# A change to a kernel

A Trainium2 kernel in raw Bass. Each change is traced through the code before it is run; then its result is given, and at the end why.

## The inputs

From the reference program:

~~~python
kernel_name = 'mk_decoder_preln_d1_seqx_r8_c47a27'
~~~

The reference program's inputs, by name, type and shape:

~~~text
x: float32 [4, 256, 256]
ctx_512: float32 [4, 1601, 64]
L0_attn_w_qkv: float32 [768, 256]
L0_attn_b_qkv: float32 [768]
L0_attn_w_out: float32 [256, 256]
L0_attn_b_out: float32 [256]
L0_xattn_Wq: float32 [2048, 256]
L0_xattn_w_kc_q: float32 [16, 128, 192]
L0_xattn_w_kc_kv: float32 [16, 128, 64]
L0_xattn_W_qr: float32 [16, 192, 64]
L0_xattn_W_kr: float32 [16, 64, 64]
L0_xattn_Wo: float32 [256, 2048]
L0_ffn_gate_w: float32 [16, 256]
L0_ffn_w_gate_up: float32 [16, 256, 352]
L0_ffn_w_down: float32 [16, 176, 256]
L0_ffn_shared_gate_up: float32 [256, 704]
L0_ffn_shared_down: float32 [352, 256]
~~~

## The kernel

This version passes the check below. Parts that the changes do not touch are left out, as marked.

~~~python
from contextlib import ExitStack
import numpy as np
import concourse.bass as bass
from concourse import mybir
from concourse.alu_op_type import AluOpType as ALU
B, S, D = 4, 256, 256
L, DC = 1601, 64
H, HK, DQ, R = 16, 128, 192, 64
E, I = 16, 176
P = 128
T = B * S
TT = T // P
KD = D // P
KT = -(-L // P)
LAST = L - (KT - 1) * P
UNITS = 4
G = B * UNITS
C = 4 * S
QT = C // P
CW = 402
NCHUNK = QT * 2
# ... lines 22 to 26 left out
def build(nc, x, ctxk, rope, wqkv, bqk, bvo, wout, wq, wkcq, wqr, wkr, wkckv, wo, gate, ffw, consts, out):
    f32, f32r = mybir.dt.float32, mybir.dt.float32r
    ACT, AX = mybir.ActivationFunctionType, mybir.AxisListType
    es = ExitStack()
    with es:
        def sb(name, shape, dt=f32):
            return es.enter_context(nc.sbuf_tensor(name, shape, dt))
        def sem(name):
            return es.enter_context(nc.semaphore(name))
        x_sb = sb("x_sb", [P, TT, D])
        hT = sb("hT", [P, KD, T])
        A_sb = sb("A_sb", [P, KD, UNITS * 256])
        Bo_sb = sb("Bo_sb", [P, 8, D])
        ident = sb("ident", [P, P])
        rank = sb("rank", [P, TT, E])
        ones64 = sb("ones64", [P, 64])
# ... lines 43 to 49 stand in the diff
        smx = sb("smx", [P, 2, 4, 2])
        big = sb("big", [P, 25088])
        def part(lo, hi, rows=P, **dims):
            a = big[0:rows, lo:hi]
            return a.rearrange("p (a n) -> p a n", **dims) if dims else a
        wq_sb = part(0, 4096, a=H)
        wkcq_sb = part(4096, 7168, a=H)
        qkT = part(7168, 11264, a=4)
        wo_sb = part(7168, 11264, a=H)
        wqkv_sb = part(11264, 12800, a=KD)
        wout_sb = part(12800, 13312, a=KD)
        v_sb = part(13312, 15360, a=TT)
# ... lines 62 to 72 stand in the diff
        accP = big[:, 14336:15360]
        nctx = big[:, 15360:15872]
        est = big[:, 15872:16384]
        corr = big[:, 16384:16896]
# ... lines 77 to 79 left out
        kvn = sb("kvn", [P, 2, KT, DC])
        mxp = sb("mxp", [P, QT, 2])
        mx = sb("mx", [P, QT])
        mrow = sb("mrow", [QT, 2, 2, P], f32r)
        arr = sb("arr", [P, 11264], f32r)
        Q1 = arr[:, 0:2048].rearrange("p (s n) -> p s n", s=2)
        Q2 = arr[:, 2048:4096].rearrange("p (s n) -> p s n", s=2)
        kcat = arr[:, 4096:7424].rearrange("p (s n) -> p s n", s=2)
        khs = arr[:, 7424:10752].rearrange("p (s n) -> p s n", s=2)
# ... lines 89 to 96 left out
        glo = arr[:, 10784:10816]
        wring = big[:, 8192:8192 + 3 * FW].rearrange("p (s n) -> p s n", s=3)
        silu = big[:, 12288:13312].rearrange("p (s n) -> p s n", s=2)
        hsu = big[:, 13312:14336].rearrange("p (s n) -> p s n", s=2)
# ... lines 101 to 107 stand in the diff
            eng.wait_ge(loads[name], 16)
        names = ["x0", "x1", "consts", "wqkv", "bias", "wout", "wkr", "wkckv", "wqr", "gate", "rope"]
        names += [f"wkcq{i}" for i in range(4)] + [f"wq{i}" for i in range(4)] + [f"wo{i}" for i in range(4)]
        for n in names:
# ... lines 112 to 140 stand in the diff
        s_evac = {"act": sem("s_evac_act"), "dve": sem("s_evac_dve")}
        def evacuated(eng, j):
            eng.wait_ge(s_evac[evac_by[j[0]]], done[j])
        s_link = sem("s_link")
# ... lines 145 to 148 left out
        s_smax = sem("s_smax")
        s_probs = sem("s_probs")
        s_const = sem("s_const")
# ... lines 152 to 155 left out
        s_khi = sem("s_khi")
        s_klo = sem("s_klo")
        s_qp = sem("s_qp")
        s_qhi = sem("s_qhi")
        s_qlo = sem("s_qlo")
        s_mch = sem("s_mch")
        s_mrd = sem("s_mrd")
        s_mx = sem("s_mx")
        s_mt = sem("s_mt")
        s_mrow = sem("s_mrow")
        s_mq = sem("s_mq")
        s_sc = sem("s_sc")
        s_exp = sem("s_exp")
        s_pv = sem("s_pv")
        s_addD = sem("s_addD")
        s_addP = sem("s_addP")
        s_acc = sem("s_acc")
        s_ctx = sem("s_ctx")
        s_sum = sem("s_sum")
# ... lines 175 to 179 left out
        s_l3 = sem("s_l3")
# ... lines 181 to 210 left out
        def kgroup(i):
            return range(4 * i, min(4 * i + 4, KT))
# ... lines 213 to 218 left out
        def _(sp):
# ... lines 220 to 241 left out
            sp.wait_ge(s_bank, filled[("S", B - 1)])
# ... lines 243 to 245 left out
            for g in range(-1, G - 1):
                if g >= 0 and g % UNITS == 0 and g // UNITS + 1 < B:
                    sp.wait_ge(s_kraw, g // UNITS + 1)
                    sp.dma_start(kraw[:, :, :], ctxk[g // UNITS + 1]).then_inc(ld_ctx, 16)
                n = g + 1
                sp.wait_ge(s_mrow, n + 1)
                if n >= 2:
                    sp.wait_ge(s_sc, 2 * KT * (n - 1))
                for half in range(2):
                    sp.dma_start(Q2[64 + half:65 + half, n % 2, :].rearrange("o (t q) -> o t q", t=QT).bitcast(f32),
                                 mrow[:, n % 2, half, :].bitcast(f32)).then_inc(s_mq, 16)
            for c in range(NF):
                if c == 0:
                    sp.wait_ge(s_pv, KT * G)
                    sp.wait_ge(s_acc, G)
# ... lines 261 to 264 left out
            for i in range(4):
                sp.wait_ge(s_fin, i + 1)
                sp.dma_start(out[:, 2 * i:2 * i + 2, :], x_sb[:, 2 * i:2 * i + 2, :]).then_inc(s_out, 16)
            sp.wait_ge(s_out, 64)
        @block.tensor
# ... lines 270 to 285 stand in the diff
                if kind in ("LT1", "LT2"):
                    k, half = i % 2, i // 2
                    if j == ("LT1", 0):
# ... lines 289 to 295 stand in the diff
                        arrived(pe, "wqkv")
                    evacuated(pe, ("LT1", 2 * half + 1))
                    for k in range(KD):
                        last = mm(ps[:, bk, :], wqkv_sb[:, k, m * P:(m + 1) * P], hT[:, k, half * 512:half * 512 + 512],
# ... lines 300 to 313 left out
                elif kind == "T":
                    pe.wait_ge(s_probs, i + 1)
# ... lines 316 to 334 left out
                elif kind == "D":
                    if i % 4 == 0:
                        arrived(pe, f"wkcq{i // 4}")
                        arrived(pe, f"wq{i // 4}")
                    for b in range(2):
                        last = mm(ps[0:96, bk, b * D:(b + 1) * D], wkcq_sb[:, i, 96 * b:96 * b + 96], wq_sb[:, i, :],
                                  start=True, stop=True)
# ... lines 342 to 361 stand in the diff
                    arrived(pe, f"wo{i}")
                    for t in range(2):
                        for r in range(2):
                            hh = 4 * i + 2 * r + t
                            last = mm(ps[64 * r:64 * r + 64, bk, t * D:(t + 1) * D], wkckv_sb[:, hh, :], wo_sb[:, hh, :],
                                      start=True, stop=True)
                elif kind == "K":
                    if i == 0:
                        pe.wait_ge(s_rope, 1)
                    last = key_transposes(bk, 0, i)
# ... lines 372 to 448 stand in the diff
                        if g + 1 < G and slot in SLOTS[CHUNKS[kt]]:
                            max_chunk(g + 1, chunks_beside(kt)[SLOTS[CHUNKS[kt]].index(slot)])
                    scores(g, kt, between)
                    if kt == KT - 1 and g + 2 < G:
# ... lines 453 to 466 left out
                    if g + 1 < G and kt == 11:
                        if g:
                            pe.wait_ge(s_rec, g)
                        if g % UNITS == 2 and g // UNITS + 1 < B:
                            pe.wait_ge(s_klo, 4 * (g // UNITS + 1))
# ... lines 472 to 474 left out
            for i in range(4):
                pe.wait_ge(s_norm, UNITS * (i + 1))
                if i == 0:
                    pe.wait_ge(s_exp, 2 * KT * G)
                    pe.wait_ge(s_ctx, G)
                    pe.wait_ge(s_rec, G)
                for t2 in range(2):
                    for p8 in range(8):
                        u, t = divmod(p8, 2)
                        last = mm(ps[:, i, t2 * D:(t2 + 1) * D], ctxn[:, UNITS * i + u, t * S + t2 * P:t * S + (t2 + 1) * P],
                                  Bo_sb[:, p8, :], start=p8 == 0, stop=p8 == 7)
                last.then_inc(s_o2, 1)
            for i in range(4):
# ... lines 488 to 494 stand in the diff
            pe.wait_ge(s_gs, 2)
            pe.wait_ge(s_x2, 4)
            for t in range(TT):
                terms = [(a, w, k) for k in range(KD) for a, w in ((xhi, ghi), (xlo, ghi), (xhi, glo))]
# ... lines 499 to 502 left out
            def up(n):
# ... lines 504 to 510 left out
                for gu in range(2):
# ... lines 512 to 514 left out
                    for m, (w, a, k) in enumerate(terms):
                        at = (k * 2 + gu) * P
# ... lines 517 to 524 left out
                mm(ps[:, 6, :], whi[0:64, c % 2, FW - P:FW], cT[:, tok], start=True, stop=True).then_inc(s_u, 1)
            def down(n):
# ... lines 527 to 529 left out
                at = 2 * KD * P
# ... lines 531 to 549 left out
        def _(act):
            acts = nc.scalar.activation
            chain = [0]
            nc.scalar.preload_act_table_set("natural_log_exp_and_others")
            def link(ins):
                chain[0] += 1
                ins.then_inc(s_alink, 1)
                act.wait_ge(s_alink, chain[0])
            def ln_estimate(n):
# ... lines 559 to 608 stand in the diff
                    act.wait_ge(s_pv, n - 3)
                    g4, kt4 = divmod(n - 4, KT)
                    if kt4 % 2 == 0:
                        act.wait_ge(s_addD, 6 * g4 + releasedD(kt4))
                    else:
                        act.wait_ge(s_addP, 5 * g4 + releasedP(kt4))
                for half in range(2):
                    act.wait_ge(s_sc, 2 * n + half + 1)
                    acts(probs[0:m, n % 4, half * 512:half * 512 + 512], ps[0:m, half, :], ACT.Exp).then_inc(s_exp, 1)
            def query_high(g):
                act.wait_ge(s_qp, g + 1)
                if g >= 2:
                    act.wait_ge(s_sc, 2 * KT * (g - 1))
                for r in range(2):
                    for dup in range(2):
                        last = acts(Q1[64 * dup:64 * dup + 64, g % 2, 512 * r:512 * r + 512], ps[64 * r:64 * r + 64, 4, :], ACT.Copy)
                last.then_inc(s_qhi, 1)
            def key_high(b, i):
                act.wait_ge(s_ktr, 4 * (b - 1) + i + 1)
                if i == 0 and b >= 2:
                    act.wait_ge(s_sc, 2 * KT * UNITS * (b - 1))
                w = len(kgroup(i)) * P
                at = slice(4 * P * i, 4 * P * i + w)
                acts(kcat[0:64, b % 2, at], ps[0:64, 3, 0:w], ACT.Copy).then_inc(s_khi, 1)
                acts(khs[0:64, b % 2, at], ps[0:64, 3, 0:w], ACT.Copy).then_inc(s_khi, 1)
            def read_context(g):
                act.wait_ge(s_pv, KT * (g + 1))
                if g:
                    act.wait_ge(s_norm, g)
                acts(nctx, ps[:, 2, :], ACT.Copy, scale=-1.0).then_inc(s_ctx, 1)
            def estimate(g):
                act.wait_ge(s_sum, g + 1)
                if g:
# ... lines 642 to 649 stand in the diff
                    if kt == 0 and g:
                        read_context(g - 1)
                    if kt == 3 and g:
                        estimate(g - 1)
# ... lines 654 to 661 left out
            for i in range(4):
                k, half = i % 2, i // 2
                act.wait_ge(s_l3, i + 1)
                acts(xhi[:, k, half * 512:half * 512 + 512], ps[:, 4 + i, :], ACT.Copy).then_inc(s_xhi, 1)
            act.wait_ge(s_rsub, 1)
            acts(rt[:, 1, :, :], rt[:, 0, :, :], ACT.Exp).then_inc(s_rexp, 1)
            def weights_high(c):
# ... lines 669 to 671 left out
                acts(whi[:, c % 2, :], wring[:, c % 3, :], ACT.Copy).then_inc(s_whi, 1)
# ... lines 673 to 676 left out
            acts(cT[0:E + 1, :].rearrange("p (b n) -> p b n", b=2), ps[0:E + 1, 6:8, :], ACT.Copy).then_inc(s_cthi, 1)
# ... lines 678 to 689 left out
        def _(pool):
            chain = [0]
            def link(ins):
                chain[0] += 1
                ins.then_inc(s_plink, 1)
                pool.wait_ge(s_plink, chain[0])
# ... lines 696 to 700 left out
            def rotate(b):
# ... lines 702 to 710 left out
                ins = nc.gpsimd.tensor_tensor(kt2[:, :, hd:DC], kraw[:, :, 0:hd], kcos[:, 1, :, hd:DC], ALU.mult)
# ... lines 712 to 737 left out
            for c in range(NF):
                pool.wait_ge(ld_ffw[c % 3], 16 * (c // 3 + 1))
                pool.wait_ge(s_whi, c + 1)
                nc.gpsimd.tensor_tensor(wlo[:, c % 2, 0:FW - P], wring[:, c % 3, 0:FW - P],
                                        whi[:, c % 2, 0:FW - P].bitcast(f32), ALU.subtract).then_inc(s_wlo, 1)
        @block.vector
        def _(dve):
            V = nc.vector
            chain = [0]
            def link(ins):
                chain[0] += 1
                ins.then_inc(s_link, 1)
                dve.wait_ge(s_link, chain[0])
            def layer_norm(n, half):
                for t in range(4):
                    ins = V.bn_stats(stats[:, t, :], x_sb[:, 4 * half + t, :])
                link(ins)
                for t in range(4):
                    ins = V.bn_aggr(mv[:, t, :], stats[:, t, :])
                link(ins)
                V.tensor_scalar(lnw[:, 0, :], mv[:, :, 1], EPS, None, ALU.add).then_inc(s_ln_var, 1)
                dve.wait_ge(s_ln_est, n + 1)
                link(V.tensor_tensor(lnw[:, 3, :], lnw[:, 2, :], lnw[:, 2, :], ALU.mult))
# ... lines 761 to 827 stand in the diff
                    dve.wait_ge(s_const, 1)
                for r in range(2):
                    last = V.tensor_tensor(Q2[0:64, g % 2, 512 * r:512 * r + 512], ps[64 * r:64 * r + 64, 4, :],
                                           Q1[0:64, g % 2, 512 * r:512 * r + 512].bitcast(f32), ALU.subtract)
                last.then_inc(s_qlo, 1)
            def key_low(b, i):
                dve.wait_ge(s_khi, 8 * b + 2 * (i + 1))
                w = len(kgroup(i)) * P
                at = slice(4 * P * i, 4 * P * i + w)
                V.tensor_tensor(kcat[64:128, b % 2, at], ps[0:64, 3, 0:w], kcat[0:64, b % 2, at].bitcast(f32),
                                ALU.subtract).then_inc(s_klo, 1)
            def max_chunk(g, i):
                dve.wait_ge(s_mch, NCHUNK * g + i + 1)
                if i == 0 and g:
                    dve.wait_ge(s_mx, g)
                t, half = divmod(i, 2)
                V.reduce_max(mxp[:, t, half:half + 1], ps[:, 4 + 2 * half:6 + 2 * half, 0:CW], AX.XY).then_inc(s_mrd, 1)
            def reduce_chunks(g):
                dve.wait_ge(s_mrd, NCHUNK * (g + 1))
                if g:
                    dve.wait_ge(s_mt, g)
                V.reduce_max(mx[:, :], mxp[:, :, :], AX.X).then_inc(s_mx, 1)
            def max_rows(g):
                dve.wait_ge(s_mt, g + 1)
                if g >= 2:
                    dve.wait_ge(s_mq, 32 * (g - 1))
                link(V.tensor_scalar(mrow[:, g % 2, 0, :], ps[0:QT, 3, 0:P], -1.0, None, ALU.mult))
                V.scalar_tensor_tensor(out=mrow[:, g % 2, 1, :], in0=ps[0:QT, 3, 0:P], scalar=-1.0,
                                       in1=mrow[:, g % 2, 0, :].bitcast(f32), op0=ALU.mult, op1=ALU.subtract).then_inc(s_mrow, 1)
            def add_even(g, kt):
# ... lines 858 to 860 left out
                dve.wait_ge(s_exp, 2 * n + 2)
                a = accD[:, g % 2, :]
                if kt == 2:
                    if g >= 2:
                        dve.wait_ge(s_sum, g - 1)
                    V.tensor_tensor(a, probs[:, (n - 2) % 4, :], probs[:, n % 4, :], ALU.add).then_inc(s_addD, 1)
                else:
                    dve.wait_ge(s_addD, 6 * g + releasedD(kt) - 1)
                    V.tensor_tensor(a[0:m], a[0:m], probs[0:m, n % 4, :], ALU.add).then_inc(s_addD, 1)
            def combine(g):
# ... lines 871 to 873 left out
                V.tensor_tensor(a, a, accP, ALU.add).then_inc(s_acc, 1)
            def reciprocal_sum(g):
                dve.wait_ge(s_est, g + 1)
                if g:
# ... lines 878 to 889 stand in the diff
                        combine(g - 1)
                    if kt == 4 and g:
                        reciprocal_sum(g - 1)
                    todo = list(chunks_beside(kt)) if g + 1 < G else []
# ... lines 894 to 910 left out
            dve.wait_ge(s_sc, 2 * KT * G)
            V.tensor_copy(ghi, gate_sb[:, :]).then_inc(s_gs, 1)
            dve.wait_ge(s_gs, 1)
            V.tensor_tensor(glo, gate_sb[:, :], ghi.bitcast(f32), ALU.subtract).then_inc(s_gs, 1)
            V.memset(cT.bitcast(f32), 0.0).then_inc(s_c0, 1)
            for half in range(2):
                for i in (2 * half, 2 * half + 1):
                    dve.wait_ge(s_o2, i + 1)
                    xt = x_sb[:, 2 * i:2 * i + 2, :]
                    V.tensor_tensor(xt, xt, ps[:, i, :].rearrange("p (t n) -> p t n", t=2), ALU.add).then_inc(s_x2, 1)
                    dve.wait_ge(s_x2, i + 1)
                layer_norm(4 + half, half)
            for i in range(4):
                k, half = i % 2, i // 2
                at = slice(half * 512, half * 512 + 512)
# ... lines 926 to 971 left out
            for i in range(4):
                xt = x_sb[:, 2 * i:2 * i + 2, :]
# ... lines 974 to 998 left out
def kernel(x, ctx_512, L0_attn_w_qkv, L0_attn_b_qkv, L0_attn_w_out, L0_attn_b_out, L0_xattn_Wq, L0_xattn_w_kc_q,
# ... lines 1000 to 1003 left out
    A = np.asarray
# ... lines 1005 to 1015 left out
    arrays = {
# ... lines 1017 to 1020 left out
        "bqk": A(L0_attn_b_qkv)[:2 * D].reshape(4, P).T,
        "bvo": np.broadcast_to(np.stack([A(L0_attn_b_qkv)[2 * D:], A(L0_attn_b_out)])[None], (P, 2, D)),
        "wout": _rows(A(L0_attn_w_out).T, KD),
# ... lines 1024 to 1030 stand in the diff
        "ffw": np.concatenate([gup, down, sel], axis=2),
        "consts": consts,
    }
    nc = bacc.Bacc("TRN2", target_bir_lowering=False, num_devices=1)
    feeds, args = {}, []
    for name, a in arrays.items():
        a = np.ascontiguousarray(a)
        feeds["in_" + name] = a
        args.append(nc.dram_tensor("in_" + name, a.shape, mybir.dt.from_np(a.dtype), kind="ExternalInput").ap())
# ... lines 1040 to 1043 left out
~~~

## The check

Each version is built for the chip and then run in the instruction-level simulator with its race detector on. The run must end, and the outputs must be finite and agree with the reference within bounds. A version can fail by a data race, a semaphore race, a deadlock, NaN or inf, wrong values, a read of memory that it has not written, or a refusal by the build. The simulator fills memory that was never written with NaN and refuses most reads of bytes that still belong to an earlier tile.

## Change 1, to the kernel above

~~~diff
--- before.py
+++ after.py
@@ -43,7 +43,7 @@
         bqk_sb = sb("bqk_sb", [P, 4])
         bvo_sb = sb("bvo_sb", [P, 2, D])
         gate_sb = sb("gate_sb", [P, KD * E])
-        xn = sb("xn", [P, 4, D])
+        xn = sb("xn", [P, 2, 4, D])
         stats = sb("stats", [P, 4, 6])
         mv = sb("mv", [P, 4, 2])
         lnw = sb("lnw", [P, 5, 4])
@@ -62,11 +62,11 @@
         pr = big[:, 15360:16384].rearrange("p (s q k) -> p s q k", s=2, q=2)
         prT = part(16384, 16896, a=2)
         cxT = big[:, 16896:17920].rearrange("p (s k n) -> p s k n", s=2, k=KD)
-        wkr_sb = part(17920, 18944, R, a=H)
+        wkr_sb = part(17920, 18432, a=H // 2)
         wkckv_sb = part(18944, 19968, HK, a=H)
         wqr_sb = big[0:96, 19968:22016].rearrange("p (h b r) -> p h b r", h=H, b=2)
-        DT = big[0:96, 22016:23040].rearrange("p (s b n) -> p s b n", s=2, b=2)
-        ET = part(23040, 25088, R, a=8)
+        DT = big[0:96, 22016:24064].rearrange("p (s b n) -> p s b n", s=4, b=2)
+        ET = part(24064, 25088, a=4)
         ctxn = part(0, 8192, a=G)
         probs = part(8192, 12288, a=4)
         accD = part(12288, 14336, a=2)
@@ -101,7 +101,7 @@
         hful = big[:, 14336:15360].rearrange("p (s n) -> p s n", s=2)
         rt = big[:, 17000:17000 + 6 * TT * E].rearrange("p (a t e) -> p a t e", a=6, t=TT)
         rs = sb("rs", [P, 6, TT])
-        comb = sb("comb", [P, TT, E + 1])
+        comb = big[:, 18000:18000 + TT * (E + 1)].rearrange("p (t e) -> p t e", t=TT)
         ps = es.enter_context(nc.psum_tensor("ps", [P, 8, 512], f32))
         loads = {}
         def arrived(eng, name):
@@ -112,29 +112,36 @@
             loads[n] = sem("ld_" + n)
         ld_ctx = sem("ld_ctx")
         ld_ffw = [sem(f"ld_ffw{i}") for i in range(3)]
-        def head_jobs(h):
-            return [("D", h), ("E", h)]
-        self_jobs = [("S", 0), ("S", 1), ("T", 0), ("S", 2), ("C", 0), ("T", 1), ("O", 0), ("S", 3), ("C", 1), ("T", 2),
-                     ("O", 1), ("LN2", 0), ("C", 2), ("T", 3), ("O", 2), ("C", 3), ("O", 3), ("LN2", 1)]
-        jobs = [("LN1", 0), ("LN1", 1), ("LT1", 0), ("LT1", 1), ("LT1", 2), ("LT1", 3)]
-        jobs += [("QK", m) for m in range(8)] + [("V", j) for j in range(4)]
-        h = 0
-        for j in self_jobs:
+        early = """LN1.0 LN1.1 LT1.0 LT1.1 QK.0 QK.1 QK.2 QK.3 LT1.2 LT1.3 V.0 S.0 QK.4 S.1 V.1 QK.5 T.0 QK.6 C.0 T.1
+                   QK.7 V.2 O.0 C.1 V.3 D.0 O.1 LN2.0 D.1 D.2 E.0 D.3 K.0 K.1 E.1 K.2 K.3 LT2.0 LT2.1 A.0 A.1 D.4 D.5 QP.0"""
+        late = """D.6 E.2 S.2 D.7 S.3 E.3 T.2 D.8 C.2 T.3 A.2 A.3 O.2 C.3 D.9 D.10 O.3 LN2.1 E.4 D.11 D.12 E.5 LT2.2 LT2.3
+                  A.4 A.5 D.13 D.14 E.6 D.15 W.0 E.7 W.1 A.6 A.7 W.2 W.3"""
+        early, late = ([(a, int(b)) for a, b in (w.split(".") for w in text.split())] for text in (early, late))
+        jobs = list(early)
+        step = 0
+        for n, j in enumerate(late):
             jobs.append(j)
-            if j[0] in "SCTO":
-                jobs += head_jobs(h)
-                h += 1
-                if h % 4 == 0:
-                    jobs.append(("A", h // 4 - 1))
-        assert h == H
-        jobs += [("W", u) for u in range(4)] + [("LT2", i) for i in range(4)] + [("K", i) for i in range(4)]
+            if n >= 2 and step < NCHUNK and j[0] != "LN2":
+                jobs.append(("M", step))
+                step += 1
+                if step == NCHUNK:
+                    jobs.append(("MX", 0))
+            if j == ("LT2", 3):
+                jobs += [("MT", 0), ("MR", 0)]
+            if j == ("D", 14):
+                jobs.append(("QP", 1))
+        OTHER = ("LN1", "LN2", "QP", "M", "MX", "MT", "MR")
         evac_by = {"LT1": "act", "QK": "act", "V": "dve", "S": "act", "T": "act", "C": "dve", "O": "dve", "D": "act",
                    "E": "dve", "A": "dve", "W": "act", "LT2": "act", "K": "dve"}
-        bank_jobs = [j for j in jobs if j[0][:2] != "LN"]
-        bank_of, filled, done = {}, {}, {}
+        bank_jobs = [j for j in jobs if j[0] not in OTHER]
+        bank_of, filled, done, before, user = {}, {}, {}, {}, {}
         count = {"act": 0, "dve": 0}
         for i, j in enumerate(bank_jobs):
-            bank_of[j], filled[j] = i % 8, i + 1
+            bank_of[j] = i % 8 if j in early else i % 3
+            filled[j], before[j] = i + 1, user.get(bank_of[j])
+            user[bank_of[j]] = j
+            if j in early:
+                early_user = dict(user)
             count[evac_by[j[0]]] += 1
             done[j] = count[evac_by[j[0]]]
         s_bank = sem("s_bank")
@@ -270,16 +277,90 @@
         def _(pe):
             mm = nc.tensor.matmul
             def fresh_bank(j):
-                i = filled[j] - 1
-                if i >= 8:
-                    evacuated(pe, bank_jobs[i - 8])
+                if before[j]:
+                    evacuated(pe, before[j])
             def key_transposes(out_bank, b, i):
                 for n, kt in enumerate(kgroup(i)):
                     last = nc.tensor.transpose(ps[0:DC, out_bank, n * P:(n + 1) * P], kvn[:, b % 2, kt, :], ident[:, :])
                 return last
+            def scores(g, kt, between):
+                n, b, m = KT * g + kt, g // UNITS, P if kt < KT - 1 else LAST
+                if kt == 0:
+                    pe.wait_ge(s_qhi, g + 1)
+                    pe.wait_ge(s_qlo, g + 1)
+                for half in range(2):
+                    cols = slice(half * 512, half * 512 + 512)
+                    if n:
+                        pe.wait_ge(s_exp, 2 * n - 1 + half)
+                    mm(ps[0:m, half, :], kcat[:, b % 2, kt * P:kt * P + m], Q1[:, g % 2, cols], start=True, stop=False)
+                    if kt == 0 and half == 0:
+                        pe.wait_ge(s_mq, 32 * (g + 1))
+                    mm(ps[0:m, half, :], khs[:, b % 2, kt * P:kt * P + m], Q2[:, g % 2, cols],
+                       start=False, stop=True).then_inc(s_sc, 1)
+                    between(half)
+            def context(n, between=lambda slot: None):
+                g, kt = n // KT, n % KT
+                m = P if kt < KT - 1 else LAST
+                if kt == 0 and g:
+                    pe.wait_ge(s_ctx, g)
+                for r in range(2):
+                    pe.wait_ge(s_exp, 2 * n + r + 1)
+                    last = mm(ps[64 * r:64 * r + 64, 2, :], kvn[0:m, (g // UNITS) % 2, kt, :],
+                              probs[0:m, n % 4, r * 512:r * 512 + 512], start=kt == 0, stop=kt == KT - 1)
+                    if r == 0:
+                        between(2)
+                last.then_inc(s_pv, 1)
+                between(3)
+            def project_queries(g):
+                b, u = g // UNITS, g % UNITS
+                if g >= 1:
+                    pe.wait_ge(s_mrd, NCHUNK * g)
+                if g == 0:
+                    evacuated(pe, ("LT2", 1))
+                    for bank in range(3, 8):
+                        evacuated(pe, early_user[bank])
+                if g == 1:
+                    pe.wait_ge(s_qhi, 1)
+                    pe.wait_ge(s_qlo, 1)
+                for t in range(2):
+                    for k in range(KD):
+                        last = mm(ps[:, 4, t * S:(t + 1) * S], A_sb[:, k, u * 256 + t * P:u * 256 + (t + 1) * P],
+                                  hT[:, k, b * S:(b + 1) * S], start=k == 0, stop=k == KD - 1)
+                last.then_inc(s_qp, 1)
+            def max_chunk(g, i):
+                c = NCHUNK * g + i
+                if i == 0:
+                    pe.wait_ge(s_qhi, g + 1)
+                    pe.wait_ge(s_qlo, g + 1)
+                if i >= 2 or g:
+                    pe.wait_ge(s_mrd, c - 1)
+                t, half = divmod(i, 2)
+                for q in range(2):
+                    at = (2 * half + q) * CW
+                    last = mm(ps[:, 4 + 2 * (c % 2) + q, 0:CW], Q1[:, g % 2, t * P:(t + 1) * P],
+                              kcat[:, (g // UNITS) % 2, at:at + CW], start=True, stop=True)
+                last.then_inc(s_mch, 1)
+            def transpose_max(g):
+                pe.wait_ge(s_mx, g + 1)
+                nc.tensor.transpose(ps[0:QT, 3, 0:P], mx[:, :], ident[:, :]).then_inc(s_mt, 1)
+            def add_up(g):
+                pe.wait_ge(s_acc, g + 1)
+                if g + 1 < G:
+                    pe.wait_ge(s_mrow, g + 2)
+                for r in range(2):
+                    last = mm(ps[64 * r:64 * r + 64, 3, :], ones64[:, :], accD[:, g % 2, r * 512:r * 512 + 512],
+                              start=True, stop=True)
+                last.then_inc(s_sum, 1)
             for kind, i in jobs:
                 j = (kind, i)
-                if kind[:2] == "LN":
+                if kind == "QP":
+                    evacuated(pe, ("A", 2 * i + 1))
+                    project_queries(i)
+                elif kind == "M":
+                    max_chunk(0, i)
+                elif kind == "MT":
+                    transpose_max(0)
+                if kind in OTHER:
                     continue
                 bk = bank_of[j]
                 fresh_bank(j)
@@ -289,7 +370,7 @@
                         pe.wait_ge(loads["consts"], 32)
                     pe.wait_ge(s_xn, (half + 1) if kind == "LT1" else half + 3)
                     for t in range(4):
-                        last = nc.tensor.transpose(ps[:, bk, t * P:(t + 1) * P], xn[:, t, k * P:(k + 1) * P], ident[:, :])
+                        last = nc.tensor.transpose(ps[:, bk, t * P:(t + 1) * P], xn[:, half, t, k * P:(k + 1) * P], ident[:, :])
                 elif kind == "QK":
                     m, half = i % 4, i // 4
                     if i == 0:
@@ -342,20 +423,21 @@
                 elif kind == "E":
                     if i == 0:
                         arrived(pe, "wqr")
-                    evacuated(pe, ("D", i))
+                    evacuated(pe, ("D", 2 * i + 1))
                     for b in range(2):
-                        last = mm(ps[0:R, bk, 0:D], wqr_sb[:, i, b, :], DT[:, i % 2, b, :], start=b == 0, stop=b == 1)
+                        for r in range(2):
+                            last = mm(ps[R * r:R * r + R, bk, 0:D], wqr_sb[:, 2 * i + r, b, :], DT[:, (2 * i + r) % 4, b, :],
+                                      start=b == 0, stop=b == 1)
                 elif kind == "A":
                     if i == 0:
                         arrived(pe, "wkr")
-                    evacuated(pe, ("E", 4 * i + 3))
+                    u, t = divmod(i, 2)
+                    evacuated(pe, ("E", 2 * u + 1))
+                    rows = slice(R * t, R * t + R)
                     for k in range(KD):
                         for r in range(2):
-                            for t in range(2):
-                                hh = 4 * i + 2 * r + t
-                                at = k * 256 + t * P + r * 64
-                                last = mm(ps[:, bk, at:at + 64], ET[:, hh % 8, k * P:(k + 1) * P], wkr_sb[:, hh, :],
-                                          start=True, stop=True)
+                            last = mm(ps[:, bk, k * P + r * DC:k * P + (r + 1) * DC], ET[rows, (2 * u + r) % 4, k * P:(k + 1) * P],
+                                      wkr_sb[rows, 2 * u + r, :], start=True, stop=True)
                 elif kind == "W":
                     if i == 0:
                         arrived(pe, "wkckv")
@@ -372,77 +454,6 @@
                 last.then_inc(s_bank, 1)
             pe.wait_ge(s_evac["act"], count["act"])
             pe.wait_ge(s_evac["dve"], count["dve"])
-            def scores(g, kt, between):
-                n, b, m = KT * g + kt, g // UNITS, P if kt < KT - 1 else LAST
-                if kt == 0:
-                    pe.wait_ge(s_qhi, g + 1)
-                    pe.wait_ge(s_qlo, g + 1)
-                for half in range(2):
-                    cols = slice(half * 512, half * 512 + 512)
-                    if n:
-                        pe.wait_ge(s_exp, 2 * n - 1 + half)
-                    mm(ps[0:m, half, :], kcat[:, b % 2, kt * P:kt * P + m], Q1[:, g % 2, cols], start=True, stop=False)
-                    if kt == 0 and half == 0:
-                        pe.wait_ge(s_mq, 32 * (g + 1))
-                    mm(ps[0:m, half, :], khs[:, b % 2, kt * P:kt * P + m], Q2[:, g % 2, cols],
-                       start=False, stop=True).then_inc(s_sc, 1)
-                    between(half)
-            def context(n, between=lambda slot: None):
-                g, kt = n // KT, n % KT
-                m = P if kt < KT - 1 else LAST
-                if kt == 0 and g:
-                    pe.wait_ge(s_ctx, g)
-                for r in range(2):
-                    pe.wait_ge(s_exp, 2 * n + r + 1)
-                    last = mm(ps[64 * r:64 * r + 64, 2, :], kvn[0:m, (g // UNITS) % 2, kt, :],
-                              probs[0:m, n % 4, r * 512:r * 512 + 512], start=kt == 0, stop=kt == KT - 1)
-                    if r == 0:
-                        between(2)
-                last.then_inc(s_pv, 1)
-                between(3)
-            def project_queries(g):
-                b, u = g // UNITS, g % UNITS
-                if g >= 1:
-                    pe.wait_ge(s_mrd, NCHUNK * g)
-                if g == 0:
-                    evacuated(pe, ("LT2", 3))
-                if g == 1:
-                    pe.wait_ge(s_qhi, 1)
-                    pe.wait_ge(s_qlo, 1)
-                for t in range(2):
-                    for k in range(KD):
-                        last = mm(ps[:, 4, t * S:(t + 1) * S], A_sb[:, k, u * 256 + t * P:u * 256 + (t + 1) * P],
-                                  hT[:, k, b * S:(b + 1) * S], start=k == 0, stop=k == KD - 1)
-                last.then_inc(s_qp, 1)
-            def max_chunk(g, i):
-                c = NCHUNK * g + i
-                if i == 0:
-                    pe.wait_ge(s_qhi, g + 1)
-                    pe.wait_ge(s_qlo, g + 1)
-                if i >= 2 or g:
-                    pe.wait_ge(s_mrd, c - 1)
-                t, half = divmod(i, 2)
-                for q in range(2):
-                    at = (2 * half + q) * CW
-                    last = mm(ps[:, 4 + 2 * (c % 2) + q, 0:CW], Q1[:, g % 2, t * P:(t + 1) * P],
-                              kcat[:, (g // UNITS) % 2, at:at + CW], start=True, stop=True)
-                last.then_inc(s_mch, 1)
-            def transpose_max(g):
-                pe.wait_ge(s_mx, g + 1)
-                nc.tensor.transpose(ps[0:QT, 3, 0:P], mx[:, :], ident[:, :]).then_inc(s_mt, 1)
-            def add_up(g):
-                pe.wait_ge(s_acc, g + 1)
-                if g + 1 < G:
-                    pe.wait_ge(s_mrow, g + 2)
-                for r in range(2):
-                    last = mm(ps[64 * r:64 * r + 64, 3, :], ones64[:, :], accD[:, g % 2, r * 512:r * 512 + 512],
-                              start=True, stop=True)
-                last.then_inc(s_sum, 1)
-            project_queries(0)
-            for i in range(NCHUNK):
-                max_chunk(0, i)
-            transpose_max(0)
-            project_queries(1)
             for g in range(G):
                 for kt in range(KT):
                     def between(slot, g=g, kt=kt):
@@ -488,7 +499,7 @@
                 k, half = i % 2, i // 2
                 pe.wait_ge(s_xn, 5 + half)
                 for t in range(4):
-                    last = nc.tensor.transpose(ps[:, 4 + i, t * P:(t + 1) * P], xn[:, t, k * P:(k + 1) * P], ident[:, :])
+                    last = nc.tensor.transpose(ps[:, 4 + i, t * P:(t + 1) * P], xn[:, half, t, k * P:(k + 1) * P], ident[:, :])
                 last.then_inc(s_l3, 1)
             pe.wait_ge(s_xhi, 4)
             pe.wait_ge(s_xlo, 4)
@@ -559,50 +570,6 @@
                 act.wait_ge(s_ln_var, n + 1)
                 link(acts(lnw[:, 1, :], lnw[:, 0, :], ACT.Ln))
                 acts(lnw[:, 2, :], lnw[:, 1, :], ACT.Exp, scale=-0.5).then_inc(s_ln_est, 1)
-            for kind, i in jobs:
-                j = (kind, i)
-                if kind in ("LN1", "LN2"):
-                    ln_estimate(i + (2 if kind == "LN2" else 0))
-                    continue
-                if kind == "K":
-                    act.wait_ge(s_bank, filled[j])
-                    w = len(kgroup(i)) * P
-                    if i == 0:
-                        act.wait_ge(s_const, 1)
-                    at = slice(4 * P * i, 4 * P * i + w)
-                    acts(kcat[0:64, 0, at], ps[0:64, bank_of[j], 0:w], ACT.Copy).then_inc(s_khi, 1)
-                    acts(khs[0:64, 0, at], ps[0:64, bank_of[j], 0:w], ACT.Copy).then_inc(s_khi, 1)
-                    continue
-                if evac_by[kind] != "act":
-                    continue
-                act.wait_ge(s_bank, filled[j])
-                bk = ps[:, bank_of[j], :]
-                if kind in ("LT1", "LT2"):
-                    k, half = i % 2, i // 2
-                    last = acts(hT[:, k, half * 512:half * 512 + 512], bk, ACT.Copy)
-                elif kind == "QK":
-                    m, half = i % 4, i // 4
-                    if i == 0:
-                        act.wait_ge(loads["bias"], 32)
-                    last = acts(qkT[:, m, half * 512:half * 512 + 512], bk, ACT.Identity, bias=bqk_sb[:, m:m + 1])
-                elif kind == "S":
-                    act.wait_ge(s_smax, i + 1)
-                    if i >= 2:
-                        act.wait_ge(s_bank, filled[("T", i - 2)])
-                    for q in range(2):
-                        last = acts(pr[:, i % 2, q, :], bk[:, q * S:(q + 1) * S], ACT.Exp, scale=D ** -0.5,
-                                    bias=smx[:, i % 2, 1, q:q + 1], accum_out=smx[:, i % 2, 2, q:q + 1])
-                elif kind == "T":
-                    if i:
-                        act.wait_ge(s_bank, filled[("C", i - 1)])
-                    last = acts(prT[:, :, :], bk.rearrange("p (k q) -> p k q", k=2), ACT.Copy)
-                elif kind == "D":
-                    if i >= 2:
-                        act.wait_ge(s_bank, filled[("E", i - 2)])
-                    last = acts(DT[:, i % 2, :, :], bk[0:96].rearrange("p (b n) -> p b n", b=2), ACT.Copy)
-                elif kind == "W":
-                    last = acts(Bo_sb[:, 2 * i:2 * i + 2, :], bk.rearrange("p (t n) -> p t n", t=2), ACT.Copy)
-                last.then_inc(s_evac["act"], 1)
             def exponentials(g, kt):
                 n, m = KT * g + kt, P if kt < KT - 1 else LAST
                 if n >= 4:
@@ -642,8 +609,54 @@
                     act.wait_ge(s_rec, g)
                 link(acts(est, ps[:, 3, :], ACT.Ln))
                 acts(est, est, ACT.Exp, scale=-1.0).then_inc(s_est, 1)
-            query_high(0)
-            query_high(1)
+            for kind, i in jobs:
+                j = (kind, i)
+                if kind in ("LN1", "LN2"):
+                    ln_estimate(i + (2 if kind == "LN2" else 0))
+                    continue
+                if kind == "QP":
+                    query_high(i)
+                if kind in OTHER:
+                    continue
+                if kind == "K":
+                    act.wait_ge(s_bank, filled[j])
+                    w = len(kgroup(i)) * P
+                    if i == 0:
+                        act.wait_ge(s_const, 1)
+                    at = slice(4 * P * i, 4 * P * i + w)
+                    acts(kcat[0:64, 0, at], ps[0:64, bank_of[j], 0:w], ACT.Copy).then_inc(s_khi, 1)
+                    acts(khs[0:64, 0, at], ps[0:64, bank_of[j], 0:w], ACT.Copy).then_inc(s_khi, 1)
+                    continue
+                if evac_by[kind] != "act":
+                    continue
+                act.wait_ge(s_bank, filled[j])
+                bk = ps[:, bank_of[j], :]
+                if kind in ("LT1", "LT2"):
+                    k, half = i % 2, i // 2
+                    last = acts(hT[:, k, half * 512:half * 512 + 512], bk, ACT.Copy)
+                elif kind == "QK":
+                    m, half = i % 4, i // 4
+                    if i == 0:
+                        act.wait_ge(loads["bias"], 32)
+                    last = acts(qkT[:, m, half * 512:half * 512 + 512], bk, ACT.Identity, bias=bqk_sb[:, m:m + 1])
+                elif kind == "S":
+                    act.wait_ge(s_smax, i + 1)
+                    if i >= 2:
+                        act.wait_ge(s_bank, filled[("T", i - 2)])
+                    for q in range(2):
+                        last = acts(pr[:, i % 2, q, :], bk[:, q * S:(q + 1) * S], ACT.Exp, scale=D ** -0.5,
+                                    bias=smx[:, i % 2, 1, q:q + 1], accum_out=smx[:, i % 2, 2, q:q + 1])
+                elif kind == "T":
+                    if i:
+                        act.wait_ge(s_bank, filled[("C", i - 1)])
+                    last = acts(prT[:, :, :], bk.rearrange("p (k q) -> p k q", k=2), ACT.Copy)
+                elif kind == "D":
+                    if i >= 4:
+                        act.wait_ge(s_bank, filled[("E", i // 2 - 2)])
+                    last = acts(DT[:, i % 4, :, :], bk[0:96].rearrange("p (b n) -> p b n", b=2), ACT.Copy)
+                elif kind == "W":
+                    last = acts(Bo_sb[:, 2 * i:2 * i + 2, :], bk.rearrange("p (t n) -> p t n", t=2), ACT.Copy)
+                last.then_inc(s_evac["act"], 1)
             for g in range(G):
                 for kt in range(KT):
                     exponentials(g, kt)
@@ -761,67 +774,12 @@
                 link(V.tensor_tensor(lnw[:, 3, :], lnw[:, 3, :], lnw[:, 0, :], ALU.mult))
                 link(V.tensor_scalar(lnw[:, 3, :], lnw[:, 3, :], -0.5, 1.5, ALU.mult, ALU.add))
                 link(V.tensor_tensor(lnw[:, 4, :], lnw[:, 3, :], lnw[:, 2, :], ALU.mult))
-                if n in (1, 2, 3):
-                    j = {1: ("LT1", 1), 2: ("LT1", 3), 3: ("LT2", 1)}[n]
-                    dve.wait_ge(s_bank, filled[j])
-                elif n == 4:
-                    dve.wait_ge(s_bank, filled[("LT2", 3)])
-                elif n == 5:
-                    dve.wait_ge(s_l3, 2)
+                if n >= 2:
+                    dve.wait_ge(s_bank, filled[("LT1" if n < 4 else "LT2", 2 * half + 1)])
                 for t in range(4):
-                    ins = V.tensor_scalar(xn[:, t, :], x_sb[:, 4 * half + t, :], mv[:, t, 0:1], lnw[:, 4, t:t + 1],
+                    ins = V.tensor_scalar(xn[:, half, t, :], x_sb[:, 4 * half + t, :], mv[:, t, 0:1], lnw[:, 4, t:t + 1],
                                           ALU.subtract, ALU.mult)
                 ins.then_inc(s_xn, 1)
-            for kind, i in jobs:
-                j = (kind, i)
-                if kind == "LN1":
-                    arrived(dve, f"x{i}")
-                    layer_norm(i, i)
-                elif kind == "LN2":
-                    layer_norm(2 + i, i)
-                elif kind == "S":
-                    dve.wait_ge(s_bank, filled[j])
-                    if i >= 2:
-                        dve.wait_ge(s_probs, i - 1)
-                    link(V.reduce_max(smx[:, i % 2, 0, :], ps[:, bank_of[j], :].rearrange("p (q k) -> p q k", q=2), AX.X))
-                    V.tensor_scalar(smx[:, i % 2, 1, :], smx[:, i % 2, 0, :], -D ** -0.5, None, ALU.mult).then_inc(s_smax, 1)
-                elif kind == "T":
-                    evacuated(dve, ("S", i))
-                    link(V.reciprocal(smx[:, i % 2, 3, :], smx[:, i % 2, 2, :]))
-                    for q in range(2):
-                        ins = V.tensor_scalar(pr[:, i % 2, q, :], pr[:, i % 2, q, :], smx[:, i % 2, 3, q:q + 1], None, ALU.mult)
-                    ins.then_inc(s_probs, 1)
-                elif kind == "K":
-                    w = len(kgroup(i)) * P
-                    at = slice(4 * P * i, 4 * P * i + w)
-                    dve.wait_ge(s_khi, 2 * (i + 1))
-                    V.tensor_tensor(kcat[64:128, 0, at], ps[0:64, bank_of[j], 0:w], kcat[0:64, 0, at].bitcast(f32),
-                                    ALU.subtract).then_inc(s_evac["dve"], 1)
-                elif evac_by[kind] == "dve":
-                    dve.wait_ge(s_bank, filled[j])
-                    bk = ps[:, bank_of[j], :]
-                    if kind == "V":
-                        if i == 0:
-                            dve.wait_ge(loads["bias"], 32)
-                        ins = V.tensor_tensor(v_sb[:, 2 * i:2 * i + 2, :], bk.rearrange("p (t n) -> p t n", t=2),
-                                              bvo_sb[:, 0:1, :].broadcast_to([P, 2, D]), ALU.add)
-                    elif kind == "C":
-                        if i >= 2:
-                            dve.wait_ge(s_bank, filled[("O", i - 2)])
-                        ins = V.tensor_copy(cxT[:, i % 2, :, :], bk.rearrange("p (k n) -> p k n", k=2))
-                    elif kind == "O":
-                        xt = x_sb[:, 2 * i:2 * i + 2, :]
-                        link(V.tensor_tensor(xt, xt, bk.rearrange("p (t n) -> p t n", t=2), ALU.add))
-                        ins = V.tensor_tensor(xt, xt, bvo_sb[:, 1:2, :].broadcast_to([P, 2, D]), ALU.add)
-                    elif kind == "E":
-                        if i >= 8:
-                            dve.wait_ge(s_bank, filled[("A", i // 4 - 2)])
-                        ins = V.tensor_copy(ET[:, i % 8, :], bk[0:R, 0:D])
-                    elif kind == "A":
-                        ins = V.tensor_copy(A_sb[:, :, i * 256:(i + 1) * 256], bk.rearrange("p (k n) -> p k n", k=2))
-                    ins.then_inc(s_evac["dve"], 1)
-                    if kind == "O":
-                        evacuated(dve, j)
             def query_low(g):
                 dve.wait_ge(s_qhi, g + 1)
                 if g == 0:
@@ -878,12 +836,66 @@
                     dve.wait_ge(s_norm, g)
                 link(V.tensor_tensor(corr, est, ps[:, 3, :], ALU.mult))
                 V.scalar_tensor_tensor(out=corr, in0=corr, scalar=-2.0, in1=est, op0=ALU.add, op1=ALU.mult).then_inc(s_rec, 1)
-            query_low(0)
-            for i in range(NCHUNK):
-                max_chunk(0, i)
-            reduce_chunks(0)
-            max_rows(0)
-            query_low(1)
+            for kind, i in jobs:
+                j = (kind, i)
+                if kind == "LN1":
+                    arrived(dve, f"x{i}")
+                    layer_norm(i, i)
+                elif kind == "LN2":
+                    layer_norm(2 + i, i)
+                elif kind == "QP":
+                    query_low(i)
+                elif kind == "M":
+                    max_chunk(0, i)
+                elif kind == "MX":
+                    reduce_chunks(0)
+                elif kind == "MR":
+                    max_rows(0)
+                elif kind == "MT":
+                    pass
+                elif kind == "S":
+                    dve.wait_ge(s_bank, filled[j])
+                    if i >= 2:
+                        dve.wait_ge(s_probs, i - 1)
+                    link(V.reduce_max(smx[:, i % 2, 0, :], ps[:, bank_of[j], :].rearrange("p (q k) -> p q k", q=2), AX.X))
+                    V.tensor_scalar(smx[:, i % 2, 1, :], smx[:, i % 2, 0, :], -D ** -0.5, None, ALU.mult).then_inc(s_smax, 1)
+                elif kind == "T":
+                    evacuated(dve, ("S", i))
+                    link(V.reciprocal(smx[:, i % 2, 3, :], smx[:, i % 2, 2, :]))
+                    for q in range(2):
+                        ins = V.tensor_scalar(pr[:, i % 2, q, :], pr[:, i % 2, q, :], smx[:, i % 2, 3, q:q + 1], None, ALU.mult)
+                    ins.then_inc(s_probs, 1)
+                elif kind == "K":
+                    w = len(kgroup(i)) * P
+                    at = slice(4 * P * i, 4 * P * i + w)
+                    dve.wait_ge(s_khi, 2 * (i + 1))
+                    V.tensor_tensor(kcat[64:128, 0, at], ps[0:64, bank_of[j], 0:w], kcat[0:64, 0, at].bitcast(f32),
+                                    ALU.subtract).then_inc(s_evac["dve"], 1)
+                elif evac_by[kind] == "dve":
+                    dve.wait_ge(s_bank, filled[j])
+                    bk = ps[:, bank_of[j], :]
+                    if kind == "V":
+                        if i == 0:
+                            dve.wait_ge(loads["bias"], 32)
+                        ins = V.tensor_tensor(v_sb[:, 2 * i:2 * i + 2, :], bk.rearrange("p (t n) -> p t n", t=2),
+                                              bvo_sb[:, 0:1, :].broadcast_to([P, 2, D]), ALU.add)
+                    elif kind == "C":
+                        if i >= 2:
+                            dve.wait_ge(s_bank, filled[("O", i - 2)])
+                        ins = V.tensor_copy(cxT[:, i % 2, :, :], bk.rearrange("p (k n) -> p k n", k=2))
+                    elif kind == "O":
+                        xt = x_sb[:, 2 * i:2 * i + 2, :]
+                        link(V.tensor_tensor(xt, xt, bk.rearrange("p (t n) -> p t n", t=2), ALU.add))
+                        ins = V.tensor_tensor(xt, xt, bvo_sb[:, 1:2, :].broadcast_to([P, 2, D]), ALU.add)
+                    elif kind == "E":
+                        if i >= 4:
+                            dve.wait_ge(s_bank, filled[("A", 2 * (i // 2 - 2) + 1)])
+                        ins = V.tensor_copy(ET[:, i % 4, :], bk[:, 0:D])
+                    elif kind == "A":
+                        ins = V.tensor_copy(A_sb[:, :, i * P:(i + 1) * P], bk[:, 0:2 * P].rearrange("p (k n) -> p k n", k=2))
+                    ins.then_inc(s_evac["dve"], 1)
+                    if kind == "O":
+                        evacuated(dve, j)
             for g in range(G):
                 for kt in range(KT):
                     if kt == 1 and g:
@@ -1024,7 +1036,7 @@
         "wq": A(L0_xattn_Wq).reshape(H, HK, D).transpose(1, 0, 2),
         "wkcq": A(L0_xattn_w_kc_q).transpose(1, 0, 2),
         "wqr": A(L0_xattn_W_qr).reshape(H, 2, 96, R).transpose(2, 0, 1, 3),
-        "wkr": A(L0_xattn_W_kr).transpose(2, 0, 1),
+        "wkr": A(L0_xattn_W_kr).reshape(H // 2, 2, DC, R).transpose(1, 3, 0, 2).reshape(P, H // 2, DC),
         "wkckv": A(L0_xattn_w_kc_kv).transpose(1, 0, 2),
         "wo": A(L0_xattn_Wo).reshape(D, H, HK).transpose(2, 1, 0),
         "gate": A(L0_ffn_gate_w).T.reshape(KD, P, E).transpose(1, 0, 2).reshape(P, KD * E),
~~~

### Trace

1. The hunks, in order.
   - `xn` doubles to [P,2,4,D].
   - `wkr_sb`, `DT` and `ET` are repacked inside `big`.
   - `comb` moves into `big[:,18000:18136]`.
   - The job list becomes `early`/`late` with QP, M, MX, MT and MR inside it. Banks are i%8, then i%3.
   - On PE, helpers move up, E and A change, and the old prologue goes.
   - `xn` is indexed by half.
   - ACT and DVE job loops move below their helpers. The D and E slot waits and the layer-norm waits change.
   - The host array `wkr` is reshaped.

2. `xn` and layer norm. For n=1 the wait on `filled[("LT1",1)]` is gone. Does LN1.1 overwrite `mv` while LN1.0's last `tensor_scalar` still reads it? `link(ins)` after bn_stats waits for an instruction issued behind that reader, and the Trainium skill gives VectorE a strict FIFO. `lnw` rows are rewritten after further links. `xn` itself goes to half 1. For n=2..5 the waits are LT1.1, LT1.3, LT2.1, LT2.3: exactly the last readers of that half. The `s_xn` thresholds 1,2,3,4,5,6 follow LN order.

3. Layout in `big`. `wkr_sb` is 8*64=512 columns (17920:18432), `DT` 4*2*256=2048 (22016:24064), `ET` 4*256=1024 (24064:25088). None overlap. `comb` is 8*17=136 columns, clear of `rt` (ends 17768), but inside `wkr_sb`'s span. `wkr_sb` is last read by A.7, long before routing. Lines that fill `comb` are left out, including whichever sets its column E; an early write there would collide with the weight load, and no printed line shows one.

4. Space. `xn` adds 4096 B and `comb` gives back 544 B, a net of 3552 B. Printed tensors sum to about 199,100 B against about 212,800 B, but some allocations may be unseen, so no total can be formed.

5. Head algebra. Host `wkr` becomes row 64t+r', column i = head 2i+t. E.i puts head 2i+r at partitions 64r, slot i%4. A.i with u,t=divmod(i,2) pairs `ET[rows,(2u+r)%4]` with `wkr_sb[rows,2u+r]`: head 4u+2r+t, the old `hh`. The output goes to `A_sb` columns (2u+t)*128+r*64, the old `u*256 + t*P + r*64`. `bk[:,0:2*P]` holds k*128+n, and every column is written. Both operands start at partition 64t. In E, the two r groups write different quadrants, so each `start` clears only its own bits by the skill's PSUM page. A.0 and A.1 use different row tiles but separate banks (4 and 5), so no row-tile clash arises.

6. Slots. D.4 waits on E.0, D.6 on E.1, D.14 on E.5: the readers of the slot being reused. All stand earlier in the list (E.5 precedes D.13). E.4 and E.5 wait on A.1, E.6 and E.7 on A.3, and A.3 stands before E.4. E.i waits on D.2i+1, which always precedes it: E.0 after D.2, E.4 after D.10, E.7 after D.15.

7. Banks. Early bank jobs number 40 (0..39); the last eight are K2, K3, LT2.0, LT2.1, A0, A1, D4, D5 on banks 0..7. D.6 is index 40, bank 1, `before`=K3; E.2 is bank 2 after LT2.0; S.2 is bank 0 after K2. QP.0 takes bank 4 and the M chunks 4..7, MT bank 3. Could they hit an unread early bank? `for bank in range(3, 8): evacuated(pe, early_user[bank])` closes that. Late jobs stay on banks 0..2, and the final `s_evac` waits precede `scores`.

8. M jobs. They start at n=2 (S.2) and skip LN2.1, so M.15 and MX follow E.4. MT and MR follow LT2.3, and QP.1 follows D.14. M.0 waits `s_qhi`, `s_qlo` ≥1; M.2 waits `s_mrd` ≥1, freeing its bank pair; M.15 waits 14. QP.1 waits `s_mrd` ≥16, then reuses bank 4, and DVE's `query_low` follows `s_qhi`. Later `max_chunk(1,0)` waits for both at 2.

9. Data for QP and M. Does M read `kcat` before K fills it? QP.0 waits `evacuated(A,1)`, a DVE count above K.3's, and each K subtraction waited `s_khi` 2(i+1). So both halves of `kcat`, and `khs`, are there. QP.0 reads `A_sb` 0:256 (A.0, A.1) and `hT` half 0 (LT2.0, LT2.1, both waited). QP.1 waits A.3. The dropped LT2.3 wait matters only to b≥2, after the final evacuation wait.

10. Overwriting `hT`. LT2.0 and LT2.1 are after QK.0–7 and V.0–3 in PE order, and ACT waits `s_bank`; matmuls complete in order.

11. Does any cross-engine wait point forward? S.2 waits T.0 and probs 1; T.3 waits C.2; C.3 waits O.1; LN2.0 follows O.1 and LN2.1 follows O.3. PE T.i needs DVE T.i, which needs only ACT S.i. MT needs MX, listed earlier. S.0 precedes QK.4 and C.0 precedes V.1, so a left-out wait for the last QK or V there would hang; those PE lines are not printed. S.0 needs only `qkT` half 0 (QK.0–3), and C.0 only V.0.

12. The `wo` load on SP waits for S.3, which now comes with QK.7 already behind it, so the shared `qkT` bytes are finished. W stands after S.3, and `wo` needs nothing later. The mrow DMA waits `s_mrow`, incremented by MR.

13. Name scope. The generator evaluates `(early, late)` at once. ACT, PE and DVE helpers are all defined above the loops that call them, and each engine handles or skips every kind in `OTHER`.

14. Weighing. No fault follows from printed lines. The riskiest new access is M and QP on banks 3..7 beside running jobs, closed by the `early_user` waits and the i%3 banks. What remains open is unseen: the `comb` fill and the S and C waits. The forecast is a pass.

Verdict before the run: it passes the check (chance of passing: 77 in 100).

### Result

The version passed the check.

## Why change 1 passed

A near version failed with a data race:

~~~text
PsumBankConflict: PSUM bank conflict (core 0): PE WRITE(ps) and the earlier PE WRITE(ps) both use PSUM bank 4, partitions 0-31, and nothing orders them: the earlier instruction is PE instruction #118 and engine PE is only synchronized with PE instructions through #104. PSUM collision: two Tensor Engine matmuls from different row tiles (stationary operands at SBUF partitions 0 and 64, tiling mode 64x128) write the same PSUM bank quadrant (partitions 0-127 and 0-127) without ordering. The PE array runs different row tiles of one tiling mode concurrently; on trn2 this is NRT error 1004 (PSUM_COLLISION) at 4 or more fp32 columns per matmul and silently wrong sums at 1-2 columns.
[cut]
~~~

From that version to this one:

~~~diff
--- before.py
+++ after.py
@@ -114,7 +114,7 @@
         ld_ffw = [sem(f"ld_ffw{i}") for i in range(3)]
         early = """LN1.0 LN1.1 LT1.0 LT1.1 QK.0 QK.1 QK.2 QK.3 LT1.2 LT1.3 V.0 S.0 QK.4 S.1 V.1 QK.5 T.0 QK.6 C.0 T.1
-                   QK.7 V.2 O.0 C.1 V.3 D.0 O.1 LN2.0 D.1 D.2 E.0 D.3 K.0 K.1 E.1 K.2 K.3 LT2.0 LT2.1 A.0 D.4 D.5 QP.0"""
-        late = """D.6 E.2 S.2 D.7 S.3 E.3 T.2 D.8 C.2 T.3 A.1 O.2 C.3 D.9 D.10 O.3 LN2.1 E.4 D.11 D.12 E.5 LT2.2 LT2.3
-                  A.2 D.13 D.14 E.6 D.15 W.0 E.7 W.1 A.3 W.2 W.3"""
+                   QK.7 V.2 O.0 C.1 V.3 D.0 O.1 LN2.0 D.1 D.2 E.0 D.3 K.0 K.1 E.1 K.2 K.3 LT2.0 LT2.1 A.0 A.1 D.4 D.5 QP.0"""
+        late = """D.6 E.2 S.2 D.7 S.3 E.3 T.2 D.8 C.2 T.3 A.2 A.3 O.2 C.3 D.9 D.10 O.3 LN2.1 E.4 D.11 D.12 E.5 LT2.2 LT2.3
+                  A.4 A.5 D.13 D.14 E.6 D.15 W.0 E.7 W.1 A.6 A.7 W.2 W.3"""
         early, late = ([(a, int(b)) for a, b in (w.split(".") for w in text.split())] for text in (early, late))
         jobs = list(early)
@@ -355,5 +355,5 @@
                 j = (kind, i)
                 if kind == "QP":
-                    evacuated(pe, ("A", i))
+                    evacuated(pe, ("A", 2 * i + 1))
                     project_queries(i)
                 elif kind == "M":
@@ -432,12 +432,11 @@
                     if i == 0:
                         arrived(pe, "wkr")
-                    evacuated(pe, ("E", 2 * i + 1))
+                    u, t = divmod(i, 2)
+                    evacuated(pe, ("E", 2 * u + 1))
+                    rows = slice(R * t, R * t + R)
                     for k in range(KD):
                         for r in range(2):
-                            for t in range(2):
-                                pair, rows = 2 * i + r, slice(R * t, R * t + R)
-                                at = k * 256 + t * P + r * 64
-                                last = mm(ps[:, bk, at:at + 64], ET[rows, pair % 4, k * P:(k + 1) * P], wkr_sb[rows, pair, :],
-                                          start=True, stop=True)
+                            last = mm(ps[:, bk, k * P + r * DC:k * P + (r + 1) * DC], ET[rows, (2 * u + r) % 4, k * P:(k + 1) * P],
+                                      wkr_sb[rows, 2 * u + r, :], start=True, stop=True)
                 elif kind == "W":
                     if i == 0:
@@ -891,8 +890,8 @@
                     elif kind == "E":
                         if i >= 4:
-                            dve.wait_ge(s_bank, filled[("A", i // 2 - 2)])
+                            dve.wait_ge(s_bank, filled[("A", 2 * (i // 2 - 2) + 1)])
                         ins = V.tensor_copy(ET[:, i % 4, :], bk[:, 0:D])
                     elif kind == "A":
-                        ins = V.tensor_copy(A_sb[:, :, i * 256:(i + 1) * 256], bk.rearrange("p (k n) -> p k n", k=2))
+                        ins = V.tensor_copy(A_sb[:, :, i * P:(i + 1) * P], bk[:, 0:2 * P].rearrange("p (k n) -> p k n", k=2))
                     ins.then_inc(s_evac["dve"], 1)
                     if kind == "O":
~~~

The easiest place to break was job A. `wkr_sb` and `ET` now pack two heads at partitions 0–63 and 64–127, so `rows = slice(R * t, R * t + R)` selects a different row tile for each t.

The kernel is kept right by `u, t = divmod(i, 2)`. It fixes t for a whole job, so all four matmuls of one A job share a row tile. The t=0 and t=1 jobs take separate banks: A.0 bank 4, A.1 bank 5, later A.2 bank 2 and A.3 bank 0. Reuse of a bank by a later bank job waits in `fresh_bank`.

The near version ran `for t in range(2)` inside one job, so matmuls from partitions 0 and 64 wrote one bank back to back with no wait. Its A.0 was also bank 4. The message names bank 4, SBUF partitions 0 and 64, and mode 64x128; the pair is likely A.0's first t=0 and t=1 matmuls. Disjoint columns do not help.

The rule is in the message and in the Trainium skill's PSUM page: different row tiles of one tiling mode may not write one bank quadrant unordered. Each matmul here is 64 columns wide, so by both sources the near version would raise error 1004 on a chip (not run).

The other listed lines follow the split: QP waits on A `2 * i + 1`, and E's slot wait names the second A job of a pair.

The trace in hindsight. The forecast was right. Step 5 decided it: it put A.0 and A.1 in banks 4 and 5 and named the row-tile clash that the near version hit. It checked only that pair; A.2/A.3 take banks 2 and 0, and the later pairs are also consecutive under i%3. Step 11 has one false detail: it says that C.0 precedes V.1, but in `early` V.1 stands before C.0, and C.0 precedes V.2 and V.3. Its conclusion is unchanged, since a wait for the last V there would still point forward. 

Steps 3, 4 and 11 left doubts on unprinted lines: the fill of `comb`, the space total, and the S and C waits on PE. The pass settles these three for the simulator and build only. The recounted figures hold: 40 early bank jobs, M.15 after E.4, and about 199,100 printed bytes.

To carry over. When operands are packed into partition halves so that a matmul's stationary operand starts at 0 or 64, list the bank and quadrants each row tile writes, and check that two row tiles of one tiling mode sharing a bank quadrant have a wait or an explicit drain between them, even if their columns are disjoint.
